# A change to a kernel

A Trainium2 kernel in Tile for eight cores. Each change is traced through the code before it is run; then its result is given, and at the end why.

## The inputs

From the reference program:

~~~python
kernel_name = 'mk_conv_seq_d2_conv_nchw256_r2_9fb0ec'
_drawn_inputs = setup_float32
def setup_float32(seed: int=0):
    np.random.seed(seed)
    _w = jnp.asarray
    def _rec_inputs():
        import jax
        import jax.numpy as jnp
        _gk = jax.random.key(0)
        x = 7.22e-05 + 1 * jax.random.normal(jax.random.fold_in(_gk, 1), (8, 128, 32, 32), jnp.float32)
        return x
    x = _rec_inputs()
    def _L0_conv_setup():
        import jax, jax.numpy as jnp
        import numpy as np
        C = 128
        C_BAR = C // 8
        key = jax.random.key(0)
        ks = jax.random.split(key, 8)
        B, H, W = (8, 32, 32)
        s = lambda fan_in: 1.0 / np.sqrt(fan_in)
        x = jax.random.normal(ks[0], (B, C, H, W), dtype=jnp.float32)
        Wf = jax.random.normal(ks[1], (C_BAR, C), dtype=jnp.float32) * s(C)
        bf = jax.random.normal(ks[2], (C_BAR,), dtype=jnp.float32) * 0.01
        Wg = jax.random.normal(ks[3], (C_BAR, C), dtype=jnp.float32) * s(C)
        bg = jax.random.normal(ks[4], (C_BAR,), dtype=jnp.float32) * 0.01
        Wh = jax.random.normal(ks[5], (C, C), dtype=jnp.float32) * s(C)
        bh = jax.random.normal(ks[6], (C,), dtype=jnp.float32) * 0.01
        gamma = jnp.full((1,), 0.5, dtype=jnp.float32)
        return {'x': x, 'Wf': Wf, 'bf': bf, 'Wg': Wg, 'bg': bg, 'Wh': Wh, 'bh': bh, 'gamma': gamma}
    _L0_conv_all = _L0_conv_setup()
    _L0_conv_in = {k: v for k, v in _L0_conv_all.items() if k in ('Wf', 'bf', 'Wg', 'bg', 'Wh', 'bh', 'gamma')}
    del _L0_conv_all
    def _L1_conv_setup():
        import jax, jax.numpy as jnp
        import numpy as np
        NUM_GROUPS = 32
        NUM_FEATURES = 128
        EPS = 1e-05
        key = jax.random.key(0)
        x = jax.random.normal(key, (32, NUM_FEATURES, 32, 32), dtype=jnp.float32)
        gamma = jnp.ones((NUM_FEATURES,), jnp.float32)
        beta = jnp.zeros((NUM_FEATURES,), jnp.float32)
        return {'x': x, 'gamma': gamma, 'beta': beta}
    _L1_conv_all = _L1_conv_setup()
    _L1_conv_in = {k: v for k, v in _L1_conv_all.items() if k in ('gamma', 'beta')}
    del _L1_conv_all
    return {'x': x, 'L0_conv_Wf': _L0_conv_in['Wf'], 'L0_conv_bf': _L0_conv_in['bf'], 'L0_conv_Wg': _L0_conv_in['Wg'], 'L0_conv_bg': _L0_conv_in['bg'], 'L0_conv_Wh': _L0_conv_in['Wh'], 'L0_conv_bh': _L0_conv_in['bh'], 'L0_conv_gamma': _L0_conv_in['gamma'], 'L1_conv_gamma': _L1_conv_in['gamma'], 'L1_conv_beta': _L1_conv_in['beta']}
def setup_float32(seed=0):
    import zlib
    import numpy as np
    out = dict(_drawn_inputs(seed))
    spreads = {'L1_conv_gamma': (1.0, 0.2), 'L1_conv_beta': (0.0, 0.1)}
    factors = {'L0_conv_bf': 5.102, 'L0_conv_bg': 8.0, 'L0_conv_bh': 3.777}
    for name, (base, spread) in spreads.items():
        noise = np.random.default_rng([zlib.crc32(name.encode()), seed]).standard_normal(out[name].shape)
        drawn = base * np.exp(spread * noise) if base else spread * noise
        out[name] = jnp.asarray(drawn.astype(out[name].dtype))
    for name, factor in factors.items():
        out[name] = (out[name] * factor).astype(out[name].dtype)
    return out
def setup_inputs():
    return {k: jnp.asarray(v).astype(jnp.bfloat16) for k, v in setup_float32(0).items()}
~~~

## The kernel

This version passes the check below.

~~~python
from concourse import mybir
from concourse.masks import make_identity
from concourse.libnrt import ArmIdentity
from concourse.kernels.custom_comms.operand import get_peer_info
F32 = mybir.dt.float32
BF16 = mybir.dt.bfloat16
F16 = mybir.dt.float16
I32 = mybir.dt.int32
U32 = mybir.dt.uint32
U16 = mybir.dt.uint16
ALU = mybir.AluOpType
AF = mybir.ActivationFunctionType
AX = mybir.AxisListType
NB, C, N = 8, 128, 1024
CB = 16
NCH = 8
GROUPS = [list(range(8))]
CHIP_NODE = 128
PARTS = (range(1, 4), range(4, 8))
Z_LO, Z_HI = 1e-25, 1e25
def input_shard_spec():
    return {"x": (("core_a", "core_b", "hbm"), None, None, None)}
def _routes():
    pa = {}
    for k in range(CHIP_NODE):
        arm = ArmIdentity(k, n=CHIP_NODE)
        pa[arm.logical] = arm.pa
    routes = {}
    for src, p in pa.items():
        routes[src] = get_peer_info(p, pa[src - src % 8])
    counts = {
        tuple(sum(bin(routes[base + r].peer_dma_mask).count("1") for r in part) for part in PARTS)
        for base in range(0, CHIP_NODE, 8)
    }
    assert len(counts) == 1
    return routes, counts.pop()
def kernel(tc, ins, outs):
    nc = tc.nc
    out = outs[0]
    x = ins["x"][0].rearrange("c h w -> c (h w)")
    outv = out.rearrange("b c h w -> c b (h w)")
    routes, arrivals = _routes()
    with (
        tc.manual_schedule(),
        tc.sbuf_pool(name="const", bufs=1) as cp,
        tc.sbuf_pool(name="work", bufs=1) as wp,
        tc.sbuf_pool(name="p", bufs=6) as pp,
        tc.sbuf_pool(name="small", bufs=3) as sp,
        tc.psum_pool(name="ps_1", bufs=1) as ps1,
    ):
        x_sb = wp.tile([C, N], BF16, name="x_sb")
        wf = cp.tile([CB, C], BF16, name="wf")
        wg = cp.tile([CB, C], BF16, name="wg")
        wh = cp.tile([C, C], BF16, name="wh")
        bf = cp.tile([CB, 1], BF16, name="bf")
        bfB = cp.tile([CB, 128], BF16, name="bfB")
        bhB = cp.tile([C, C], BF16, name="bhB")
        gam = cp.tile([C, 1], BF16, name="gam")
        g1 = cp.tile([C, 1], BF16, name="g1")
        b1 = cp.tile([C, 1], BF16, name="b1")
        g1f = cp.tile([C, 1], F32, name="g1f")
        b1f = cp.tile([C, 1], F32, name="b1f")
        warm = cp.tile([C, 512], BF16, name="warm")
        ident = cp.tile([C, C], BF16, name="ident")
        onesf = cp.tile([C, C], F32, name="onesf")
        A = cp.tile([C, C], BF16, name="A")
        bv = cp.tile([C, 1], F32, name="bv")
        whT = cp.tile([C, C], BF16, name="whT")
        gamf = cp.tile([C, 1], F32, name="gamf")
        gbh = cp.tile([C, C], F32, name="gbh")
        ident16 = cp.tile([C, C], F16, name="ident16")
        order_bits = cp.tile([C, C], I32, name="order_bits")
        v = wp.tile([C, N], BF16, name="v")
        hT = wp.tile([C, NCH, C], F32, name="hT")
        yT = wp.tile([C, NCH, C + 1], BF16, name="yT")
        y_bf = wp.tile([C, N], BF16, name="y_bf")
        y_all = [wp.tile([C, NB, 512], BF16, name=f"y_all{h}") for h in range(2)]
        cs_all = [wp.tile([C, 4, 66], F32, name=f"cs_all{h}") for h in range(2)]
        cs = wp.tile([C, 66], F32, name="cs")
        zs = wp.tile([C, NCH], F32, name="zs")
        z2 = wp.tile([C, 2], F32, name="z2")
        junk = wp.tile([C, N], BF16, name="junk")
        nc.vector.memset(warm[:], 0.0)
        nc.gpsimd.dma_start(out=bf[:], in_=ins["L0_conv_bf"][:].unsqueeze(1))
        nc.sync.dma_start(out=wf[:], in_=ins["L0_conv_Wf"][:, :])
        nc.scalar.dma_start(out=wg[:], in_=ins["L0_conv_Wg"][:, :])
        nc.sync.dma_start(out=x_sb[:, 0:512], in_=x[:, 0:512])
        nc.scalar.dma_start(out=x_sb[:, 512:1024], in_=x[:, 512:1024])
        nc.sync.dma_start(out=wh[:], in_=ins["L0_conv_Wh"][:, :])
        nc.sync.dma_start(out=bhB[:], in_=ins["L0_conv_bh"][:].unsqueeze(0).to_broadcast([C, C]))
        nc.scalar.dma_start(out=gam[:], in_=ins["L0_conv_gamma"][:].unsqueeze(0).to_broadcast([C, 1]))
        nc.scalar.preload_act_table_set("natural_log_exp_and_others")
        make_identity(nc, ident[:])
        onesb = cp.tile([C, C], BF16, name="onesb")
        nc.vector.memset(onesb[:], 1.0)
        nc.vector.memset(yT[:, :, C : C + 1], 1.0)
        pid = nc.partition_id()
        def keep_warm(o, n, cols=128):
            for _ in range(n):
                nc.tensor.matmul(o[:, 0:cols], lhsT=warm[:, 0:C], rhs=warm[:, 0:cols], start=True, stop=True)
        with tc.psum_pool(name="ps_st", bufs=1) as st:
            pA = st.tile([C, 512], F32, name="pA")
            pB = st.tile([C, 512], F32, name="pB")
            pV0 = st.tile([C, 512], F32, name="pV0")
            pV1 = st.tile([C, 512], F32, name="pV1")
            keep_warm(pV1, 1, 512)
            keep_warm(pV1, 1, 448)
            nc.tensor.matmul(pV1[:, 0:32], lhsT=warm[0:CB, 0:C], rhs=warm[0:CB, 0:32], start=True, stop=True)
            nc.tensor.matmul(pA[:, 0:C], lhsT=wf[:], rhs=wg[:], start=True, stop=True)
            nc.tensor.matmul(pB[:, 0:1], lhsT=wg[:], rhs=bf[:], start=True, stop=True)
            nc.vector.tensor_copy(out=bfB[:], in_=bf[:].to_broadcast([CB, 128]))
            nc.tensor.matmul(pV0[:, 0:128], lhsT=wg[:], rhs=bfB[:], start=True, stop=False)
            nc.vector.tensor_copy(out=A[:], in_=pA[:, 0:C])
            nc.vector.tensor_copy(out=bv[:], in_=pB[:, 0:1])
            keep_warm(pV1, 1, 152)
            nc.tensor.matmul(pV0[:, 0:128], lhsT=A[:], rhs=x_sb[:, 0:128], start=False, stop=True)
            nc.vector.tensor_copy(out=v[:, 0:128], in_=pV0[:, 0:128])
            nc.tensor.matmul(pV1[:, 0:384], lhsT=A[:], rhs=x_sb[:, 128:512], start=True, stop=True)
            nc.scalar.activation(v[:, 128:512], pV1[:, 0:384], AF.Identity, bias=bv[:, 0:1])
            keep_warm(pB[:, 128:512], 1, 288)
            s0 = [ps1.tile([C, 512], F32, name=f"hp{h}") for h in range(2)]
            for h in range(2):
                nc.tensor.matmul(s0[h][:], lhsT=v[:, 0:128], rhs=x_sb[:, h * 512 : h * 512 + 512], start=True, stop=True)
            nc.vector.tensor_copy(out=gamf[:], in_=gam[:])
            nc.vector.tensor_scalar(out=gbh[:], in0=bhB[:], scalar1=gamf[:, 0:1], scalar2=None, op0=ALU.mult)
            nc.vector.tensor_copy(out=ident16[:], in_=ident[:])
            nc.vector.memset(onesf[:], 1.0)
        with tc.psum_pool(name="ps_s", bufs=1, reuse_waits="tile") as pss:
            def scores(i, slot=None):
                s = pss.tile([C, 1024], F32, name=slot or ("sA", "sB")[1 - i % 2])
                for h in range(2):
                    sl = slice(h * 512, h * 512 + 512)
                    nc.tensor.matmul(s[:, sl], lhsT=v[:, i * 128 : i * 128 + 128], rhs=x_sb[:, sl], start=True, stop=True)
                return s
            def values(q):
                hp = ps1.tile([C, 4, C], F32, name=("hp1", "hp0")[q])
                for k in range(4):
                    i = q * 4 + k
                    nc.tensor.matmul(hp[:, k, :], lhsT=x_sb[:, i * 128 : i * 128 + 128], rhs=whT[:], start=(k == 0), stop=(k == 3), skip_group_check=True)
                return hp
            def keep_values(q, hp, lo=0, hi=4):
                n = hi - lo
                nc.vector.scalar_tensor_tensor(out=hT[:, q * 4 + lo : q * 4 + hi, :], in0=hp[:, lo:hi, :], scalar=gamf[:, 0:1], in1=gbh[:].unsqueeze(1).to_broadcast([C, n, C]), op0=ALU.mult, op1=ALU.add)
            def residual(y, b):
                for k in range(4):
                    j = b * 4 + k
                    nc.tensor.matmul(y[:, k, :], lhsT=x_sb[:, j * 128 : j * 128 + 128], rhs=ident[:], start=(k == 0), stop=False, skip_group_check=True)
            def probs(i, s, safe, between=None):
                P = pp.tile([C, N], BF16, name="P")
                if safe:
                    nm = sp.tile([C, 1], F32, name="nm")
                    nc.vector.tensor_reduce(out=nm[:], in_=s[:], axis=AX.X, op=ALU.max, negate=True)
                    nc.scalar.activation(P[:], s[:], AF.Exp, bias=nm[:, 0:1], accum_out=zs[:, i : i + 1])
                elif isinstance(s, list):
                    for h in range(2):
                        sl = slice(h * 512, h * 512 + 512)
                        nc.scalar.activation(P[:, sl], s[h][:], AF.Exp)
                        nc.vector.tensor_scalar(out=junk[:, sl], in0=P[:, sl], scalar1=1.0, scalar2=0.0, op0=ALU.mult, op1=ALU.add, accum_out=z2[:, h : h + 1])
                        if h == 0:
                            between()
                    nc.vector.tensor_tensor(out=zs[:, i : i + 1], in0=z2[:, 0:1], in1=z2[:, 1:2], op=ALU.add)
                else:
                    nc.scalar.activation(P[:], s[:], AF.Exp, accum_out=zs[:, i : i + 1])
                return P
            def inverse(i):
                rr = sp.tile([C, 1], F32, name="rr")
                nc.vector.reciprocal(rr[:], zs[:, i : i + 1])
                return rr
            def scaled(i, rr=None):
                rr = inverse(i) if rr is None else rr
                hn = sp.tile([C, C], BF16, name="hn")
                nc.vector.tensor_scalar(out=hn[:], in0=hT[:, i, :], scalar1=rr[:, 0:1], scalar2=None, op0=ALU.mult)
                return hn
            def mix(i, P, hn, ys, js=range(NCH)):
                for j in js:
                    nc.tensor.matmul(ys[j // 4][:, j % 4, :], lhsT=P[:, j * 128 : j * 128 + 128], rhs=hn[:], start=False, stop=(i == NCH - 1), skip_group_check=True)
            rb = wp.tile([C, C], F32, name="rb")
            rc = wp.tile([C, 1], F32, name="rc")
            sq = wp.tile([C, 1], F32, name="sq")
            dg = wp.tile([C, C], F32, name="dg")
            hc = wp.tile([C, 1], F32, name="hc")
            cap = wp.tile([C, 1], F32, name="cap")
            def moments(ys, G, sqb, tp, check=False):
                good = None
                ysq = wp.tile([C, NCH, C], BF16, name="ysq")
                if check:
                    lo = wp.tile([C, NCH], F32, name="lo")
                    cnt = wp.tile([C, 1], F32, name="cnt")
                    flag = wp.tile([1, 1], I32, name="flag")
                    fl = pss.tile([C, 1024], F32, name="sA")
                    nc.vector.tensor_scalar(out=lo[:], in0=zs[:], scalar1=Z_LO, scalar2=None, op0=ALU.is_ge)
                    nc.vector.scalar_tensor_tensor(out=lo[:], in0=zs[:], scalar=Z_HI, in1=lo[:], op0=ALU.is_le, op1=ALU.mult, accum_out=cnt[:])
                    nc.tensor.matmul(fl[0:1, 0:1], lhsT=onesf[:, 0:1], rhs=cnt[:], start=True, stop=True)
                def square(eng, lo_, hi_):
                    eng.tensor_tensor(out=ysq[:, lo_:hi_, :], in0=yT[:, lo_:hi_, 0:C], in1=yT[:, lo_:hi_, 0:C], op=ALU.mult)
                for k in (0, 2):
                    nc.vector.tensor_copy(out=yT[:, k : k + 2, 0:C], in_=ys[0][:, k : k + 2, :])
                    nc.scalar.copy(yT[:, 4 + k : 6 + k, 0:C], ys[1][:, k : k + 2, :])
                square(nc.gpsimd, 0, 1)
                square(nc.vector, 4, 6)
                square(nc.vector, 2, 4)
                square(nc.vector, 1, 2)
                if check:
                    nc.scalar.copy(flag[:], fl[0:1, 0:1])
                nc.scalar.activation(ysq[:, 6:8, :], yT[:, 6:8, 0:C], AF.Square)
                for j in (0, 1, 4, 5, 2, 3, 6, 7):
                    nc.tensor.matmul(G[:, 0 : C + 1], lhsT=yT[:, j, 0:C], rhs=yT[:, j, :], start=(j == 0), stop=(j == 7))
                order = (0, 4, 5, 2, 3, 1, 6, 7)
                for j in order:
                    nc.tensor.matmul(sqb[:, 0:C], lhsT=onesb[:], rhs=ysq[:, j, :], start=(j == order[0]), stop=(j == order[-1]), skip_group_check=True)
                for j in range(NCH):
                    nc.tensor.transpose(tp[:, (j // 4) * 1024 + (j % 4) * 128 : (j // 4) * 1024 + (j % 4) * 128 + 128], yT[:, j, 0:C], ident[:])
                if check:
                    good = nc.values_load(flag[0:1, 0:1], min_val=0, max_val=C * NCH)
                nc.vector.scalar_tensor_tensor(out=dg[:], in0=G[:, 0:C], scalar=1e-24, in1=ident[:], op0=ALU.max, op1=ALU.mult, accum_out=sq[:])
                nc.vector.tensor_scalar(out=cs[:, 64:65], in0=G[:, C : C + 1], scalar1=1.0 / 4096.0, scalar2=None, op0=ALU.mult)
                nc.scalar.activation(rc[:], sq[:], AF.Ln)
                nc.vector.tensor_scalar(out=cs[:, 65:66], in0=sq[:], scalar1=1.0 / 4096.0, scalar2=1e-5 / 4.0, op0=ALU.mult, op1=ALU.add)
                nc.scalar.activation(rb[:], sqb[:, 0:C], AF.Ln)
                nc.vector.tensor_scalar(out=hc[:], in0=rc[:], scalar1=-0.5, scalar2=None, op0=ALU.mult)
                nc.scalar.activation(cap[:], rc[:], AF.Exp, scale=-0.5)
                nc.scalar.activation(rb[:], rb[:], AF.Exp, scale=-0.5, bias=hc[:, 0:1])
                nc.vector.tensor_scalar(out=cap[:], in0=cap[:], scalar1=1e12, scalar2=None, op0=ALU.mult)
                nc.vector.scalar_tensor_tensor(out=cs[:, 0:64].bitcast(F16), in0=rb[:], scalar=cap[:, 0:1], in1=G[:, 0:C], op0=ALU.min, op1=ALU.mult)
                return good
            def pack(tp):
                keep_warm(pss.tile([C, 1024], F32, name="sA"), 6)
                nc.scalar.activation(y_bf[:, 0:512], tp[:, 0:512], AF.Copy, scale=g1f[:, 0:1])
                nc.vector.tensor_scalar(out=y_bf[:, 512:1024], in0=tp[:, 1024:1536], scalar1=g1f[:, 0:1], scalar2=None, op0=ALU.mult)
            s_tiles = {1: scores(1)}
            def weights():
                pW = ps1.tile([C, 1024], BF16, name="yTa")
                nc.tensor.transpose(pW[:, 0:C], wh[:], ident[:])
                nc.vector.tensor_copy(out=whT[:], in_=pW[:, 0:C])
            Ps = [probs(0, s0, False, weights)]
            s_tiles[2] = scores(2)
            pV2 = ps1.tile([C, 512], F32, name="hp0")
            nc.tensor.matmul(pV2[:], lhsT=A[:], rhs=x_sb[:, 512:1024], start=True, stop=True)
            def keep_v2(lo, hi):
                nc.vector.tensor_scalar(out=v[:, 512 + lo : 512 + hi], in0=pV2[:, lo:hi], scalar1=bv[:, 0:1], scalar2=None, op0=ALU.add)
            hp = values(0)
            ys = [ps1.tile([C, 4, C], F32, name=n) for n in ("yTa", "yTb")]
            for b in range(2):
                residual(ys[b], b)
            rr = inverse(0)
            keep_values(0, hp, 0, 1)
            Ps += [probs(i, s_tiles.pop(i), False) for i in (1, 2)]
            hn = scaled(0, rr)
            keep_v2(0, 256)
            s_tiles[3] = scores(3)
            mix(0, Ps[0], hn, ys)
            s_tiles[4] = scores(4)
            keep_values(0, hp, 1, 2)
            hn = scaled(1)
            keep_v2(256, 512)
            keep_values(0, hp, 2, 4)
            rr = inverse(2)
            hn2 = scaled(2, rr)
            def attend(i):
                Ps.append(probs(i, s_tiles.pop(i), False))
            mix(1, Ps[1], hn, ys)
            attend(3)
            s_tiles[5] = scores(5)
            attend(4)
            hp = values(1)
            hn3 = scaled(3)
            keep_values(1, hp)
            with tc.collective(replica_groups=GROUPS, shared_outs=[cs_all[0][:], cs_all[1][:], y_all[0][:], y_all[1][:]], sems=4) as cc:
                nc.gpsimd.iota(order_bits[:], pattern=[[1, C]], base=-2147483648, channel_multiplier=0)
                nc.gpsimd.dma_start(out=g1[:], in_=ins["L1_conv_gamma"][:].unsqueeze(1))
                nc.gpsimd.dma_start(out=b1[:], in_=ins["L1_conv_beta"][:].unsqueeze(1))
                nc.gpsimd.tensor_copy(out=g1f[:], in_=g1[:])
                nc.gpsimd.tensor_copy(out=b1f[:], in_=b1[:])
                front, back = range(4), range(4, NCH)
                mix(2, Ps[2], hn2, ys, front)
                s_tiles[6] = scores(6)
                attend(5)
                mix(2, Ps[2], hn2, ys, back)
                mix(3, Ps[3], hn3, ys, front)
                s_tiles[7] = scores(7)
                attend(6)
                mix(3, Ps[3], hn3, ys, back)
                attend(7)
                for i in range(4, NCH):
                    mix(i, Ps[i], scaled(i), ys)
                sqb, G = [ps1.tile([C, 512], F32, name=n) for n in ("hp0", "hp1")]
                tp = pss.tile([C, 2048], BF16, name="sB")
                good = moments(ys, G, sqb, tp, check=True)
                with tc.If(good < C * NCH):
                    for b in range(2):
                        residual(ys[b], b)
                    for i in range(NCH):
                        s = scores(i, "sA")
                        P = probs(i, s, True)
                        hn = scaled(i)
                        mix(i, P, hn, ys)
                    moments(ys, G, sqb, tp)
                pack(tp)
                for arm in tc.SwitchCoreId([mybir.EngineType.Pool], n=CHIP_NODE):
                    r = arm.logical % 8
                    to = routes[arm.logical]
                    how = dict(pid=to.peer_pid, routing_id=to.peer_routing_id, dma_engine_mask=to.peer_dma_mask)
                    if r == 0:
                        cc.wait_entry_barrier(synchronizes=[])
                    else:
                        cc.remote_dma(cs_all[r // 4][:, r % 4, :], cs[:], remote_sem=cc.sems[r // 4], **how)
                        for h in range(2):
                            cc.remote_dma(y_all[h][:, r, :], y_bf[:, h * 512 : h * 512 + 512], remote_sem=cc.sems[2 + h], **how)
                with tc.If(pid == 0):
                    CC = pss.tile([C, 1024], F32, name="sA")
                    nc.vector.tensor_copy(out=cs_all[0][:, 0, 64:66], in_=cs[:, 64:66])
                    nc.tensor.matmul(CC[:, 0:C], lhsT=ident16[:], rhs=cs[:, 0:64].bitcast(F16), start=True, stop=False)
                    wps = ps1.tile([C, 512], F32, name="hp0")
                    keep_warm(wps, 10)
                    cc.wait_inc(cc.sems[0], arrivals[0], acquire=[cs_all[0][:, 1:4, :]])
                    cc.wait_inc(cc.sems[1], arrivals[1], acquire=[cs_all[1][:]])
                    for h in range(2):
                        cc.wait_inc(cc.sems[2 + h], sum(arrivals), acquire=[y_all[h][:, 1:NB, :]])
                    for b in range(1, NB):
                        nc.tensor.matmul(CC[:, 0:C], lhsT=ident16[:], rhs=cs_all[b // 4][:, b % 4, 0:64].bitcast(F16), start=False, stop=(b == NB - 1))
                    keep_warm(wps, 12)
                    hl = wp.tile([C, 2, 2, NB], BF16, name="hl")
                    for h in range(2):
                        half = cs_all[h][:, :, 64:66].rearrange("p b t -> p t b")
                        bs = slice(h * 4, h * 4 + 4)
                        nc.gpsimd.tensor_copy(out=hl[:, 0, :, bs], in_=half)
                        nc.gpsimd.tensor_tensor(out=hl[:, 1, :, bs], in0=half, in1=hl[:, 0, :, bs], op=ALU.subtract)
                    na = wp.tile([C, C], F32, name="na")
                    nc.vector.scalar_tensor_tensor(out=na[:].bitcast(I32), in0=CC[:, 0:C].bitcast(I32), scalar=0x7FFFFF80, in1=order_bits[:], op0=ALU.bitwise_and, op1=ALU.bitwise_or)
                    m8 = wp.tile([C, 8], F32, name="m8")
                    nc.vector.max(out=m8[:], in_=na[:])
                    four = wp.tile([C, C], BF16, name="four")
                    first = wp.tile([C, C], BF16, name="first")
                    nc.vector.tensor_scalar(out=four[:], in0=na[:], scalar1=m8[:, 3:4], scalar2=None, op0=ALU.is_ge)
                    nc.vector.tensor_scalar(out=first[:], in0=na[:], scalar1=m8[:, 0:1], scalar2=-1.0, op0=ALU.is_ge, op1=ALU.mult)
                    MT = pss.tile([C, 1024], F32, name="sB")
                    nc.tensor.matmul(MT[:, 0:C], lhsT=ident[:], rhs=ident[:], start=True, stop=False)
                    nc.tensor.matmul(MT[:, 0:C], lhsT=four[:], rhs=ident[:], start=False, stop=False)
                    nc.tensor.matmul(MT[:, 0:C], lhsT=first[:], rhs=ident[:], start=False, stop=True)
                    MTs = wp.tile([C, C], BF16, name="MTs")
                    nc.vector.tensor_copy(out=MTs[:], in_=MT[:, 0:C])
                    ga = ps1.tile([C, 512], F32, name="hp1")
                    gs = pss.tile([C, 1024], F32, name="sA")
                    for t in (ga, gs):
                        for h in range(2):
                            nc.tensor.matmul(t[:, 0:16], lhsT=MTs[:], rhs=hl[:, h, :, :], start=(h == 0), stop=(h == 1))
                    msq = wp.tile([C, NB], F32, name="msq")
                    var = wp.tile([C, NB], F32, name="var")
                    nm1 = wp.tile([C, NB], F32, name="nm1")
                    rstd = wp.tile([C, NB], F32, name="rstd")
                    yc = wp.tile([C, N], BF16, name="yc")
                    d = wp.tile([C, NB], F32, name="d")
                    nc.scalar.activation(msq[:], ga[:, 0:8], AF.Square)
                    nc.vector.tensor_scalar(out=nm1[:], in0=gs[:, 0:8], scalar1=g1f[:, 0:1], scalar2=-1.0, op0=ALU.mult, op1=ALU.mult)
                    nc.vector.tensor_tensor(out=var[:], in0=gs[:, 8:16], in1=msq[:], op=ALU.subtract)
                    nc.scalar.activation(var[:], var[:], AF.Ln)
                    nc.scalar.activation(rstd[:], var[:], AF.Exp, scale=-0.5)
                    nc.vector.tensor_scalar(out=yc[:], in0=y_bf[:], scalar1=nm1[:, 0:1], scalar2=None, op0=ALU.add)
                    nc.gpsimd.tensor_tensor(out=d[:], in0=nm1[:], in1=rstd[:], op=ALU.mult)
                    nc.gpsimd.tensor_scalar(out=d[:], in0=d[:], scalar1=b1f[:, 0:1], scalar2=None, op0=ALU.add)
                    o_sb = wp.tile([C, NB, N], BF16, name="o_sb")
                    pieces = [(0, 0, 640), (0, 640, 1024)] + [(b, h, h + 512) for h in (0, 512) for b in range(1, NB)]
                    for k, (b, lo_, hi_) in enumerate(pieces):
                        src = yc[:, lo_:hi_] if b == 0 else y_all[lo_ // 512][:, b, :]
                        dd = b1f[:, 0:1] if b == 0 else d[:, b : b + 1]
                        nc.vector.tensor_scalar(out=o_sb[:, b, lo_:hi_], in0=src, scalar1=rstd[:, b : b + 1], scalar2=dd, op0=ALU.mult, op1=ALU.add)
                        eng = nc.sync if k % 2 == 0 else nc.scalar
                        eng.dma_start(out=outv[:, b, lo_:hi_], in_=o_sb[:, b, lo_:hi_])
~~~

## The check

Each version is built for the chip and then run in the instruction-level simulator with its race detector on. The run must end, and the outputs must be finite and agree with the reference within bounds. A version can fail by a data race, a semaphore race, a deadlock, NaN or inf, wrong values, a read of memory that it has not written, or a refusal by the build. The simulator fills memory that was never written with NaN and refuses most reads of bytes that still belong to an earlier tile. Tile gives a tile its slot at its first write; tiles of one tag take their slots in the order in which the code first writes them, while other ready work may be reordered; a deadlock over slots is found when the kernel is built.

## Change 1, to the kernel above

~~~diff
--- before.py
+++ after.py
@@ -178,8 +178,7 @@
             rc = wp.tile([C, 1], F32, name="rc")
             sq = wp.tile([C, 1], F32, name="sq")
             dg = wp.tile([C, C], F32, name="dg")
-            hc = wp.tile([C, 1], F32, name="hc")
-            cap = wp.tile([C, 1], F32, name="cap")
+            Gr = wp.tile([C, C], F32, name="Gr")
             def moments(ys, G, sqb, tp, check=False):
                 good = None
                 ysq = wp.tile([C, NCH, C], BF16, name="ysq")
@@ -214,14 +213,12 @@
                     good = nc.values_load(flag[0:1, 0:1], min_val=0, max_val=C * NCH)
                 nc.vector.scalar_tensor_tensor(out=dg[:], in0=G[:, 0:C], scalar=1e-24, in1=ident[:], op0=ALU.max, op1=ALU.mult, accum_out=sq[:])
                 nc.vector.tensor_scalar(out=cs[:, 64:65], in0=G[:, C : C + 1], scalar1=1.0 / 4096.0, scalar2=None, op0=ALU.mult)
-                nc.scalar.activation(rc[:], sq[:], AF.Ln)
+                nc.gpsimd.tensor_scalar(out=rc[:], in0=sq[:], scalar1=-0.5, scalar2=None, op0=ALU.pow)
                 nc.vector.tensor_scalar(out=cs[:, 65:66], in0=sq[:], scalar1=1.0 / 4096.0, scalar2=1e-5 / 4.0, op0=ALU.mult, op1=ALU.add)
                 nc.scalar.activation(rb[:], sqb[:, 0:C], AF.Ln)
-                nc.vector.tensor_scalar(out=hc[:], in0=rc[:], scalar1=-0.5, scalar2=None, op0=ALU.mult)
-                nc.scalar.activation(cap[:], rc[:], AF.Exp, scale=-0.5)
-                nc.scalar.activation(rb[:], rb[:], AF.Exp, scale=-0.5, bias=hc[:, 0:1])
-                nc.vector.tensor_scalar(out=cap[:], in0=cap[:], scalar1=1e12, scalar2=None, op0=ALU.mult)
-                nc.vector.scalar_tensor_tensor(out=cs[:, 0:64].bitcast(F16), in0=rb[:], scalar=cap[:, 0:1], in1=G[:, 0:C], op0=ALU.min, op1=ALU.mult)
+                nc.vector.tensor_scalar(out=Gr[:], in0=G[:, 0:C], scalar1=rc[:, 0:1], scalar2=None, op0=ALU.mult)
+                nc.scalar.activation(rb[:], rb[:], AF.Exp, scale=-0.5)
+                nc.vector.scalar_tensor_tensor(out=cs[:, 0:64].bitcast(F16), in0=rb[:], scalar=1e12, in1=Gr[:], op0=ALU.min, op1=ALU.mult)
                 return good
             def pack(tp):
                 keep_warm(pss.tile([C, 1024], F32, name="sA"), 6)
~~~

### Trace

1. The diff, in order.
   - Hunk 1 drops the `wp` tiles `hc` and `cap` ([C,1] F32 each) and adds `Gr` ([C,C] F32, 512 bytes a partition).
   - Hunk 2a replaces `nc.scalar.activation(rc[:], sq[:], AF.Ln)` by a GpSimd `tensor_scalar` with `ALU.pow` and exponent -0.5, from `sq` to `rc`, both SBUF.
   - Hunk 2b drops the `hc`, `cap`, biased `Exp` and `cap*1e12` instructions, and adds `Gr = G * rc` on VectorE, reading PSUM tile `G` (tag "hp1").
   - Hunk 2c makes `rb = Exp(-0.5*rb)` without a bias, then writes `cs[:, 0:64].bitcast(F16)` as min(rb, 1e12) * Gr.
   - No semaphore, remote transfer or loop bound changes.

2. Names. Does a line still read `hc` or `cap`? `hc` was read only as the bias of the second `Exp` and written by its `tensor_scalar`; `cap` was read in the `cap*1e12` line and the final `scalar_tensor_tensor`. All those lines are in the removed block. `rc` is still allocated, and its only reader is now the `Gr` line. No dangling name remains.

3. Space. `Gr` adds 512 bytes a partition and two [C,1] tiles go. The large tiles are `y_all` at 2 x 8 x 512 x 2 = 16 KiB, `o_sb` at 8 x 1024 x 2 = 16 KiB, `hT` at 4 KiB, `P` at 6 x 2 KiB = 12 KiB, with the rest a few KiB each. The sum stays far below about 208 KiB usable.

4. Operands of the GpSimd instruction. Does it touch PSUM? `sq` comes from `accum_out=sq[:]` of the `dg` instruction and lies in `wp`, an SBUF pool; `rc` too. The Trainium skill says GpSimd cannot access PSUM, and neither operand is there. Shapes are [128,1] to [128,1], F32 to F32. `op0=ALU.pow` with an immediate scalar is a single ALU operation with `scalar2=None`. The Trainium skill does not say whether pow is decoded on GpSimd; the printed code has no other use of it. GpSimd `tensor_scalar` itself occurs at the `d` line with `ALU.add`. This remains a small build question.

5. Order around the new GpSimd instruction. Writer of `sq`: VectorE accumulator output. Readers: GpSimd pow and VectorE `cs[:, 65:66]`. Both are reads after one write. `rc` is then read by VectorE as a pointer scalar. Does anything order GpSimd's write before it? These are ordinary tile accesses, and Tile emits semaphores from recorded dependencies; `tc.manual_schedule()` fixes order, with the existing cross-engine chains such as `square(nc.gpsimd, 0, 1)` to the matmul on `ysq` resting on the same tracking. On the fallback, `moments` runs a second time: its pow overwrites `rc` after the first call's `Gr` read, a write-after-read on tracked tiles.
   The GpSimd queue ahead holds, among others, `iota`, the two small loads, `g1f`, `b1f` and `square(0,1)`; nothing ahead waits on `rc`, so no cycle arises.

6. PSUM accesses to `G` and `sqb`. `G` is [C,512] F32, 2 KiB, one bank under tag "hp1"; `sqb` has its own bank under "hp0". `Gr` reads `G` on VectorE, as `dg` and `cs[:, 64:65]` do, so no second engine reads `G`. ScalarE reads only `sqb` for `Ln`. The new final line reads no PSUM at all, its inputs being `rb` and `Gr`. The next owner of "hp1" is `ga` in the pid 0 block; its first write must follow the last reader of `G`, now `Gr`, which precedes the `cs` write and is tracked. The VectorE instruction has one tensor input from PSUM, within the limit of one. Both inputs of the final line start at partition 0, hence one quadrant.

7. Arithmetic. Before: rb' = exp(-0.5 ln(sqb) - 0.5 ln(sq)) = 1/(|yi||yj|), capped at 1e12/|yi|, times G. After: Gr = G/|yi|, then min(1/|yj|, 1e12) * Gr. Multiplying the old min by |yi| > 0 gives the same expression, so the two agree algebraically.
   Row and column: `sq[:, 0]` is the diagonal at partition i; `sqb` column j holds the sum of squares of channel j broadcast over partitions by `onesb`. `rc` scales per partition and `rb` varies along the free axis, as before.

8. Extremes. Is `sq` positive? `dg` is max(G, 1e-24) times the identity, summed, so at least 1e-24 and pow gives at most 1e12, finite. If `sqb` were 0, Ln would meet zero, and Exp of a large positive argument is capped by min at 1e12 as before. With ordinary inputs, each channel's sum over 1024 positions is of order hundreds to thousands, and |G/|yi|| is at most |yj|, so nothing overflows F32. Final values stay near cosine range, fitting F16.

9. Accuracy of the selection. The root computes neighbours from the sum over 8 cores of the F16 cosines, with the low 7 bits replaced by index bits. Could the changed rounding flip a top-four choice? The old 1/|yi| passed through Ln and Exp, whose measured Exp error is up to 165 ULP, about 2e-5 relative; the new factor is an arithmetic power, nearer to exact, and half of the table path goes. A per-row factor does not alter the order within a row on one core, though weights across cores may shift by 1e-5; F16 rounding at 5e-4 is coarser. The old path already lived with larger errors, so a near tie would have to sit exactly between them.

10. Tables and output. `Ln`, `Exp`, `Square`, `Copy` were loaded as one set and remain; removing an `Ln` and an `Exp` adds no switch. `cs` is F32 [C,66]; columns 0:64 bitcast to F16 give 128 elements, matching `rb` and `Gr` at 128. Columns 64 and 65 keep their writers, so the remote transfer sends fully written bytes.

11. Weighing. The riskiest new access is VectorE's read of `rc` written by GpSimd, closed by the tracked tile dependency between `op0=ALU.pow` and `scalar1=rc[:, 0:1]`. The remaining doubts are support for pow on that engine and a near tie in the top four. The forecast is a pass.

Verdict before the run: it passes the check (chance of passing: 85 in 100).

### Result

The version was refused by the build.

~~~text
AssertionError: tensor_scalar on nc.gpsimd: op0=pow and op1=bypass must each be one of bypass, add, subtract, mult, max, min, is_equal, is_gt, is_ge, is_le, is_lt, the Pool engine's TENSOR_SCALAR op set (neuron-cc: NCC_IXCG966 "Instruction engine check failed (Pool)"; a bit-vector op pair is a Vector-engine-only form there, NCC_IBIR766). not_equal and the bit-vector ops run on nc.vector.tensor_scalar; divide, pow, mod and abs_max on neither engine's tensor_scalar
~~~

## Trying a fix

The build refuses the `tensor_scalar` on `nc.gpsimd` because its `op0=pow` is outside the Pool engine's listed op set; the other op, `bypass`, comes from leaving the second one out and is allowed. The line is the change's `rc` line, with exponent -0.5 on `sq`. Step 4 raised pow on this engine as a doubt and left it open. The message adds that pow runs on neither engine's `tensor_scalar`, so moving the line to `nc.vector` would not help. No other printed line uses pow. The repair must supply `sq` to the power -0.5 in `rc` from allowed operations. ScalarE can do it as exp(-0.5 ln(sq)), with the two functions that this block already uses from one table set. `Gr`, the unbiased `Exp` and the constant cap stay.

~~~diff
--- before.py
+++ after.py
@@ -214,5 +214,6 @@
                 nc.vector.scalar_tensor_tensor(out=dg[:], in0=G[:, 0:C], scalar=1e-24, in1=ident[:], op0=ALU.max, op1=ALU.mult, accum_out=sq[:])
                 nc.vector.tensor_scalar(out=cs[:, 64:65], in0=G[:, C : C + 1], scalar1=1.0 / 4096.0, scalar2=None, op0=ALU.mult)
-                nc.gpsimd.tensor_scalar(out=rc[:], in0=sq[:], scalar1=-0.5, scalar2=None, op0=ALU.pow)
+                nc.scalar.activation(rc[:], sq[:], AF.Ln)
+                nc.scalar.activation(rc[:], rc[:], AF.Exp, scale=-0.5)
                 nc.vector.tensor_scalar(out=cs[:, 65:66], in0=sq[:], scalar1=1.0 / 4096.0, scalar2=1e-5 / 4.0, op0=ALU.mult, op1=ALU.add)
                 nc.scalar.activation(rb[:], sqb[:, 0:C], AF.Ln)
~~~

Both activations have forms already built in this kernel, the in-place one included. `sq` is at least 1e-24, so `rc` is finite and at most about 1e12. Tile orders `sq` to `rc` to `Gr`, and ScalarE never reads `G`. No tile is added. A second fault could lie in the changed product: another rounding of the F16 cosines may flip a near tie in the top four. That risk is small, since the result is algebraically the old one. Chance of passing: 89 in 100.

The patched version passed the check.

The run confirms that the refusal came from the one `rc` line: with `Ln` and `Exp` in its place the version builds and passes; it was not run on a chip. The patch cures the fault. `Gr`, the unbiased `Exp` of `rb` and the constant cap stay. It gives up the move of the power to GpSimd: ScalarE again issues two `Ln` and two `Exp` here, as before the change.

## Why change 1 failed

An arithmetic op has to belong to the set that its instruction form takes on its engine, and an op left out counts as bypass. The rule comes from the build's message. Before the change `rc` came from a ScalarE activation, and the kernel's one `nc.gpsimd.tensor_scalar`, on `d`, used `ALU.add`. No value, order or buffer plays a part.

On a chip. The build refuses this version, so no program exists and nothing reaches a chip.

The trace in hindsight. Step 4 weighed the deciding point wrongly. It met the deciding line, noted that no other printed line uses pow, and left it as "a small build question". Step 11 kept it as a doubt and still forecast a pass. To forecast a pass was to assume that pow may stand in this engine's `tensor_scalar`, and nothing printed supported that.

Step 11 also ranked the read of `rc` as the riskiest access, though the instruction that writes `rc` could not be built.

The algebra of step 7 holds, and the patched version keeps it. Step 9's remark on accuracy does not carry over: in the patched version 1/|yi| passes through `Ln` and `Exp` again.

To carry over. When a change moves an arithmetic step to another engine or gives an instruction a new op, check each op, the implied bypass included, against the op set of that instruction on that engine; the message keeps pow out of `tensor_scalar` on GpSimd and on VectorE alike; an op that no passing line uses in that form is an open question that can decide the build.
